# A change to a kernel

A Trainium2 kernel in raw Bass. Each change is traced through the code before it is run; then its result is given, and at the end why.

## The inputs

From the reference program:

~~~python
kernel_name = 'mk_perceiver_d1_seqx_r4_75c85e'
~~~

The reference program's inputs, by name, type and shape:

~~~text
x: float32 [2, 64, 256]
ctx_1024: float32 [2, 1024, 256]
L0_xattn_Wq: float32 [256, 256]
L0_xattn_Wk: float32 [256, 256]
L0_xattn_Wv: float32 [256, 256]
L0_xattn_gru_wih: float32 [768, 256]
L0_xattn_gru_whh: float32 [768, 256]
L0_xattn_gru_bih: float32 [768]
L0_xattn_gru_bhh: float32 [768]
L0_xattn_slot_norm_w: float32 [256]
L0_xattn_input_norm_w: float32 [256]
L0_ffn_Wg: float32 [256, 8]
L0_ffn_bg: float32 [8]
L0_ffn_W1: float32 [8, 256, 1024]
L0_ffn_b1: float32 [8, 1024]
L0_ffn_W2: float32 [8, 1024, 256]
L0_ffn_b2: float32 [8, 256]
L0_ffn_gamma: float32 [256]
L0_ffn_beta: float32 [256]
~~~

## The kernel

This version passes the check below.

~~~python
from contextlib import ExitStack
import concourse.bass as bass
from concourse import mybir
F32 = mybir.dt.float32
I32 = mybir.dt.int32
U32 = mybir.dt.uint32
ALU = mybir.AluOpType
ACT = mybir.ActivationFunctionType
AX_X = mybir.AxisListType.X
P = 128
RSQRT_SEED = float(0x5F3759DF - (1 << 22) - (1 << 31))
PI = 3.1415927410125732
class Steps:
    def __init__(self, sem):
        self.sem, self.base, self.local, self.turn, self.per_turn = sem, 0, 0, None, 0
    def after(self, instruction):
        instruction.then_inc(self.sem, 1)
        self.local += 1
        return self.local
    def count(self, local):
        if self.turn is None:
            return self.base + local
        return self.turn * self.per_turn + (self.base + local)
    def enter(self, turn, per_turn):
        self.base, self.local, self.turn, self.per_turn = self.base + self.local, 0, turn, per_turn
    def leave(self, turns):
        assert self.local == self.per_turn, (self.local, self.per_turn)
        self.base, self.local, self.turn = self.base + turns * self.per_turn, 0, None
def perceiver_layer(nc, x, ctx, attn_w, gru_w, expert_w, cols, rows, b2, out):
    B, M, D = ctx.shape
    T = x.shape[0]
    K = T // B
    C = D // P
    E = expert_w.shape[0]
    MT = M // P
    FC = (expert_w.shape[2] // (2 * C)) // P
    FF = FC * P
    G = 3 * C
    TURNS = 3
    HEADS = 16
    DK = D // HEADS
    RMS_EPS, SUM_EPS, LN_EPS, GATE_EPS = 1e-6, 1e-6, 1e-5, 1e-8
    SCALE = float(D) ** -0.5
    assert T == P and B == 2 and C == 2
    W_SLOT, W_IN = 0, C
    B_IH = 2 * C
    B_HH = B_IH + G
    B1 = B_HH + G
    WG = B1 + E * FC
    NCOLS = WG + C * E
    R_IN, R_BG, R_GAMMA, R_BETA = 0, D, D + E, 2 * D + E
    NROWS = 3 * D + E
    assert cols.shape[1] == NCOLS and rows.shape[1] == NROWS
    with ExitStack() as stack:
        def sb(name, shape, dt=F32):
            return stack.enter_context(nc.sbuf_tensor(name, shape, dt))
        def sem(name):
            return stack.enter_context(nc.semaphore(name))
        bank = [None] * 8
        scores_ps = stack.enter_context(nc.psum_tensor("scores_ps", [P, MT, B, T], F32))
        gates_ps = stack.enter_context(nc.psum_tensor("gates_ps", [P, 4 * C, T], F32))
        for i in range(4):
            bank[i] = scores_ps[:, i * MT // 4:(i + 1) * MT // 4, :, :].rearrange("p t b k -> p (t b k)")
        for i in range(2):
            bank[4 + i] = gates_ps[:, i * 2 * C:(i + 1) * 2 * C, :].rearrange("p g k -> p (g k)")
        for i in (6, 7):
            bank[i] = stack.enter_context(nc.psum_tensor(f"bank{i}", [P, 512], F32))[:, :]
        def inside(area):
            at = [0]
            def place(shape):
                n = 1
                for k in shape[1:]:
                    n *= k
                assert at[0] + n <= area.shape[1]
                view = area[:, at[0]:at[0] + n]
                at[0] += n
                if len(shape) == 3:
                    view = view.rearrange("p (a b) -> p a b", a=shape[1])
                return view
            return place
        w1w2 = sb("w1w2", [P, E, 2 * C * FF])
        ctx_n = sb("ctx_n", [P, B, MT, D + 1])
        ctx_t = sb("ctx_t", [P, C, B * M])
        aw = sb("aw", [P, 3, C, D])
        gw = sb("gw", [P, 2, C, G * P])
        w_qk = sb("w_qk", [P, C, D])
        w_vi = sb("w_vi", [P, C, G * P])
        colv = sb("colv", [P, NCOLS])
        rowv = sb("rowv", [P, NROWS])
        b2s = sb("b2s", [E, D])
        xs = sb("xs", [P, D])
        xn = sb("xn", [P, D])
        ident = sb("ident", [P, P])
        ones = sb("ones", [P, P])
        same_batch = sb("same_batch", [P, P])
        same_slot = sb("same_slot", [P, P])
        slots = sb("slots", [P, C, T])
        attn = sb("attn", [P, MT, B, K])
        mx = sb("mx", [P, MT, B])
        den = sb("den", [P, MT, B])
        loop_tile = inside(aw[:, :, :, :].rearrange("p w c d -> p (w c d)"))
        sq = loop_tile([P, C, T])
        q_t = loop_tile([P, C, T])
        rz = loop_tile([P, 2 * C, T])
        hh = loop_tile([P, C, T])
        hq = loop_tile([P, C, T])
        rh = sb("rh", [P, C, T])
        nn = sb("nn", [P, C, T])
        u_n = sb("u_n", [P, D])
        u_t = sb("u_t", [P, C, T])
        rs_v = sb("rs_v", [P, T])
        rs_y = sb("rs_y", [P, T])
        rs_a = sb("rs_a", [P, T])
        c_v = sb("c_v", [P, 1])
        c_inv = sb("c_inv", [P, 1])
        b_rz = sb("b_rz", [P, 2 * C])
        b_hn = sb("b_hn", [P, C])
        ms = sb("ms", [P, B, MT])
        ms_v = sb("ms_v", [P, MT])
        ms_y = sb("ms_y", [P, MT])
        ms_a = sb("ms_a", [P, MT])
        r_ctx = sb("r_ctx", [P, B, MT])
        st6 = sb("st6", [P, 6])
        mv = sb("mv", [P, 2])
        s_v = sb("s_v", [P, 1])
        s_y = sb("s_y", [P, 1])
        s_a = sb("s_a", [P, 1])
        rstd = sb("rstd", [P, 1])
        later = inside(ctx_t[:, :, :].rearrange("p c m -> p (c m)"))
        x1 = later([P, D])
        red = later([P, DK])
        m_t = sb("m_t", [DK, P])
        ang = later([P, P])
        mixw = later([P, P])
        row_sum = sb("row_sum", [P, 1])
        row_inv = sb("row_inv", [P, 1])
        x2 = later([P, D])
        xf_t = later([P, C, T])
        gl = later([P, E])
        g8 = later([P, 8])
        gneg = later([P, 1])
        gsum = later([P, 1])
        ginv = later([P, 1])
        gtop = later([P, 8])
        gix = sb("gix", [P, 8], U32)
        gixf = later([P, 8])
        iota = sb("iota", [P, E])
        pick = later([P, 2, E])
        cw = later([P, E])
        cw_t = sb("cw_t", [E, P])
        h_t = later([P, 4, T])
        acc = later([P, D])
        fin = later([P, D])
        x_in, cols_in, rows_in, b2_in = sem("x_in"), sem("cols_in"), sem("rows_in"), sem("b2_in")
        aw_in, wih_in, whh_in = sem("aw_in"), sem("wih_in"), sem("whh_in")
        ctx_in = [[sem(f"ctx_in{b}_{h}") for h in range(2)] for b in range(B)]
        expert_in = [sem(f"expert_in{e}") for e in range(E)]
        out_done = sem("out_done")
        pool_step, consts_ready = sem("pool_step"), sem("consts_ready")
        vec_step = sem("vec_step")
        ln_ready = sem("ln_ready")
        ctx_sq = sem("ctx_sq")
        r_ready = sem("r_ready")
        ctx_n_act, ctx_n_vec = sem("ctx_n_act"), sem("ctx_n_vec")
        pair_t = sem("pair_t")
        pair_act, pair_vec = sem("pair_act"), sem("pair_vec")
        x_t = sem("x_t")
        w_qk_done, w_vi_done = sem("w_qk_done"), sem("w_vi_done")
        w_qk_out = sem("w_qk_out")
        w_vi_vec, w_vi_act = sem("w_vi_vec"), sem("w_vi_act")
        slots_ready = sem("slots_ready")
        sq_ready = sem("sq_ready")
        ssq_ready = sem("ssq_ready")
        q_raw = sem("q_raw")
        gh_ready = sem("gh_ready")
        q_ready = sem("q_ready")
        scores_ready = sem("scores_ready")
        shifted = sem("shifted")
        exp_ready = sem("exp_ready")
        attn_ready = sem("attn_ready")
        u_raw = sem("u_raw")
        u_n_ready = sem("u_n_ready")
        u_turned = sem("u_turned")
        u_ready = sem("u_ready")
        gx_ready = sem("gx_ready")
        r_gate = sem("r_gate")
        z_gate = sem("z_gate")
        n_pre = sem("n_pre")
        n_ready = sem("n_ready")
        slots_back = sem("slots_back")
        red_ready, m_raw, m_ready, ang_raw = sem("red_ready"), sem("m_raw"), sem("m_ready"), sem("ang_raw")
        ang_ready, sin_ready, sin2_ready, mix_exp, mix_ready = (
            sem("ang_ready"), sem("sin_ready"), sem("sin2_ready"), sem("mix_exp"), sem("mix_ready"))
        mixed = sem("mixed")
        xf_ready = sem("xf_ready")
        gate_raw, gate_ready, gate_exp, cw_ready, cw_turned, cw_t_ready, bias2 = (
            sem("gate_raw"), sem("gate_ready"), sem("gate_exp"), sem("cw_ready"), sem("cw_turned"),
            sem("cw_t_ready"), sem("bias2"))
        hidden, gelu_done, down_done, y_ready, y_folded = (
            sem("hidden"), sem("gelu_done"), sem("down_done"), sem("y_ready"), sem("y_folded"))
        fin_ready = sem("fin_ready")
        r_ps = bank[6][:, 0:C * T].rearrange("p (c k) -> p c k", c=C)
        q_ps = bank[6][:, C * T:2 * C * T].rearrange("p (c k) -> p c k", c=C)
        z_ps = gates_ps[:, 0:C, :]
        hn_ps = gates_ps[:, 2 * C:3 * C, :]
        xn_ps = gates_ps[:, 3 * C:4 * C, :]
        u_ps = bank[7][:, 0:D + 1]
        ut_ps = bank[7][:, 0:C * T].rearrange("p (c k) -> p c k", c=C)
        ssq_ps = bank[7][:, 512 - T:512]
        GROUPS = 4
        GT = MT // GROUPS
        def group(tile, g):
            return tile[:, g * GT:(g + 1) * GT]
        def own_scores(g):
            v = group(scores_ps, g).rearrange("p t b (h k) -> p t (b h) k", h=B)
            return v[:, :, 0:B * B:B + 1, :]
        pair_banks = [4, 5, 7]
        PAIRS = B * MT // 2
        def context_tile(b, t):
            return ctx_n[:, b, t, 0:D].rearrange("p (c m) -> p c m", c=C)
        def squares_at(b, t):
            o = (b * MT + t) * P
            return ctx_t[:, :, o:o + P]
        def pair_act_count(j):
            return j // 2 + 1
        def pair_vec_count(j):
            return (j + 1) // 2
        block = stack.enter_context(nc.Block())
        @block.sync
        def _(sp):
            sp.dma_start(xs[:, :], x[:, :]).then_inc(x_in, 16)
            sp.dma_start(colv[:, :], cols[:, :]).then_inc(cols_in, 16)
            sp.dma_start(aw[:, :, :, :], attn_w[:, :, :, :]).then_inc(aw_in, 16)
            def load_context(b):
                src = ctx[b].rearrange("(p t) d -> p t d", t=MT)
                for h in range(2):
                    part = slice(h * MT // 2, (h + 1) * MT // 2)
                    sp.dma_start(ctx_n[:, b, part, 0:D], src[:, part, :]).then_inc(ctx_in[b][h], 16)
            load_context(0)
            sp.dma_start(gw[:, 0, :, :], gru_w[:, 0, :, :]).then_inc(wih_in, 16)
            load_context(1)
            sp.dma_start(gw[:, 1, :, :], gru_w[:, 1, :, :]).then_inc(whh_in, 16)
            sp.dma_start(rowv[:, :], rows.to_broadcast([P, NROWS])).then_inc(rows_in, 16)
            sp.dma_start(b2s[:, :], b2[:, :]).then_inc(b2_in, 16)
            for e in range(E):
                sp.dma_start(w1w2[:, e, :], expert_w[e]).then_inc(expert_in[e], 16)
            sp.wait_ge(fin_ready, 1)
            sp.dma_start(out[:, :], fin[:, :]).then_inc(out_done, 16)
            sp.wait_ge(out_done, 16)
        @block.gpsimd
        def _(pool):
            def diagonal(m, base):
                return pool.affine_select(out=m[:, :], in_=m[:, :], compare_op=ALU.not_equal, fill=1.0,
                                          base=base, pattern=[[-1, P]], channel_multiplier=1)
            pool.memset(ident[:, :], 0.0).then_inc(pool_step, 1)
            pool.wait_ge(pool_step, 1)
            diagonal(ident, 0).then_inc(consts_ready, 1)
            pool.memset(ones[:, :], 1.0).then_inc(consts_ready, 1)
            pool.memset(ctx_n[:, :, :, D:D + 1], 1.0).then_inc(consts_ready, 1)
            pool.memset(same_batch[:, :], 0.0).then_inc(pool_step, 1)
            pool.memset(same_slot[:, :], 0.0).then_inc(pool_step, 1)
            pool.wait_ge(pool_step, 3)
            for b in range(B):
                pool.memset(same_batch[b * K:(b + 1) * K, b * K:(b + 1) * K], 1.0).then_inc(consts_ready, 1)
            pool.wait_ge(consts_ready, 3 + B)
            for i, base in enumerate((0, K, -K)):
                diagonal(same_slot, base).then_inc(pool_step, 1)
                pool.wait_ge(pool_step, 4 + i)
            pool.iota(iota[:, :], pattern=[[1, E]], base=0, channel_multiplier=0,
                      allow_small_or_imprecise_dtypes=True).then_inc(consts_ready, 1)
        CONSTS = 3 + B + 1
        @block.scalar
        def _(act):
            for b in range(B):
                for t in range(1, MT, 2):
                    act.wait_ge(ctx_in[b][t * 2 // MT], 16)
                    last = act.activation(squares_at(b, t), context_tile(b, t), ACT.Square,
                                          accum_out=ms[:, b, t:t + 1])
                last.then_inc(ctx_sq, 1)
                act.wait_ge(r_ready, b + 1)
                for t in range(1, MT, 2):
                    act.activation(ctx_n[:, b, t, 0:D], ctx_n[:, b, t, 0:D], ACT.Copy,
                                   scale=r_ctx[:, b, t:t + 1]).then_inc(ctx_n_act, 1)
                for j in range(b * MT // 2, (b + 1) * MT // 2, 2):
                    act.wait_ge(pair_t, j + 1)
                    src = bank[pair_banks[j % 3]].rearrange("p (c m) -> p c m", c=C)
                    act.activation(ctx_t[:, :, j * 2 * P:(j + 1) * 2 * P], src, ACT.Copy).then_inc(pair_act, 1)
                if b == 0:
                    act.wait_ge(w_vi_done, 1)
                    act.wait_ge(cols_in, 16)
                    act.activation(w_vi[:, 0, :], scores_ps[:, 0:3, :, :].rearrange("p t b k -> p (t b k)"),
                                   ACT.Copy, scale=colv[:, W_IN:W_IN + 1]).then_inc(w_vi_act, 1)
            with act.Fori(0, TURNS) as turn:
                for c in range(C):
                    act.wait_ge(slots_ready, turn * C + (c + 1))
                    act.activation(sq[:, c, :], slots[:, c, :], ACT.Square).then_inc(sq_ready, 1)
                for g in range(GROUPS):
                    act.wait_ge(shifted, turn * GROUPS + (g + 1))
                    act.activation(group(attn, g), group(attn, g), ACT.Exp).then_inc(exp_ready, 1)
                act.wait_ge(gx_ready, turn * 3 + 1)
                for c in range(C):
                    last = act.activation(rz[:, c, :], r_ps[:, c, :], ACT.Tanh, scale=0.5, bias=b_rz[:, c:c + 1])
                last.then_inc(r_gate, 1)
                act.wait_ge(n_pre, turn + 1)
                act.activation(nn[:, :, :], nn[:, :, :], ACT.Tanh).then_inc(n_ready, 1)
                act.wait_ge(gx_ready, turn * 3 + 3)
                for c in range(C):
                    act.activation(rz[:, C + c, :], z_ps[:, c, :], ACT.Tanh, scale=0.5,
                                   bias=b_rz[:, C + c:C + c + 1]).then_inc(z_gate, 1)
            act.wait_ge(ang_ready, 1)
            act.activation(ang[:, :], ang[:, :], ACT.Sin, scale=0.5).then_inc(sin_ready, 1)
            act.wait_ge(sin2_ready, 1)
            act.activation(mixw[:, :], mixw[:, :], ACT.Exp).then_inc(mix_exp, 1)
            act.wait_ge(gate_ready, 1)
            act.activation(gl[:, :], gl[:, :], ACT.Exp, bias=gneg[:, 0:1], accum_out=gsum[:, 0:1])\
               .then_inc(gate_exp, 1)
            for n in range(E * FC):
                act.wait_ge(hidden, n + 1)
                if n >= 4:
                    act.wait_ge(down_done, n - 3)
                act.activation(h_t[:, n % 4, :], bank[n % 4][:, 0:T], ACT.Gelu,
                               bias=colv[:, B1 + n:B1 + n + 1]).then_inc(gelu_done, 1)
        @block.tensor
        def _(pe):
            pe.wait_ge(consts_ready, 3)
            pe.wait_ge(ln_ready, 1)
            for c in range(C):
                last = pe.transpose(q_ps[:, c, :], xn[:, c * P:(c + 1) * P], ident[:, :])
            last.then_inc(x_t, 1)
            pe.wait_ge(aw_in, 16)
            for i in range(C):
                for c in range(C):
                    last = pe.matmul(bank[3][:, i * D:(i + 1) * D], aw[:, 0, c, i * P:(i + 1) * P],
                                     aw[:, 1, c, :], start=(c == 0), stop=(c == C - 1))
            last.then_inc(w_qk_done, 1)
            def turn_pair(j):
                b, t = divmod(2 * j, MT)
                pe.wait_ge(ctx_n_vec, b * MT // 2 + t // 2 + 1)
                pe.wait_ge(ctx_n_act, b * MT // 2 + t // 2 + 1)
                if j >= 3:
                    if (j - 3) % 2:
                        pe.wait_ge(pair_vec, pair_vec_count(j - 3))
                    else:
                        pe.wait_ge(pair_act, pair_act_count(j - 3))
                for c in range(C):
                    for k in range(2):
                        o = (2 * c + k) * P
                        last = pe.transpose(bank[pair_banks[j % 3]][:, o:o + P],
                                            ctx_n[:, b, t + k, c * P:(c + 1) * P], ident[:, :])
                last.then_inc(pair_t, 1)
            pe.wait_ge(wih_in, 16)
            for i in range(C):
                for o, g0, g1 in ((0, 0, 2 * C), (2 * C, 2 * C, G)) if i == 0 else ((0, 0, C), (C, C, G)):
                    at = i * G + o
                    dst = bank[at * P // 512][:, at * P % 512:at * P % 512 + (g1 - g0) * P]
                    for c in range(C):
                        last = pe.matmul(dst, aw[:, 2, c, i * P:(i + 1) * P], gw[:, 0, c, g0 * P:g1 * P],
                                         start=(c == 0), stop=(c == C - 1))
                last.then_inc(w_vi_done, 1)
            for j in range(PAIRS):
                turn_pair(j)
            pe.wait_ge(w_qk_out, 1)
            pe.wait_ge(whh_in, 16)
            pe.wait_ge(pair_act, PAIRS // 2)
            pe.wait_ge(pair_vec, PAIRS // 2)
            with pe.Fori(0, TURNS) as turn:
                def hidden_gate(gate, dst):
                    for i in range(C):
                        g = gate * C + i
                        for c in range(C):
                            last = pe.matmul(dst[:, i, :], gw[:, 1, c, g * P:(g + 1) * P], slots[:, c, :],
                                             start=(i == 0 and c == 0), stop=False, skip_group_check=True)
                    return last
                pe.wait_ge(slots_ready, (turn + 1) * C)
                hidden_gate(0, r_ps)
                pe.wait_ge(sq_ready, (turn + 1) * C)
                for c in range(C):
                    last = pe.matmul(ssq_ps, ones[:, :], sq[:, c, :], start=(c == 0), stop=(c == C - 1))
                last.then_inc(ssq_ready, 1)
                for i in range(C):
                    for c in range(C):
                        last = pe.matmul(q_ps[:, i, :], w_qk[:, c, i * P:(i + 1) * P], slots[:, c, :],
                                         start=False, stop=(c == C - 1), skip_group_check=True)
                last.then_inc(q_raw, 1)
                hidden_gate(2, hn_ps).then_inc(gh_ready, 1)
                hidden_gate(1, z_ps)
                pe.wait_ge(w_vi_act, 1)
                pe.wait_ge(w_vi_vec, 1)
                pe.wait_ge(q_ready, turn + 1)
                for g in range(GROUPS):
                    for t in range(g * GT, (g + 1) * GT):
                        for b in range(B):
                            for c in range(C):
                                o = (b * MT + t) * P
                                last = pe.matmul(scores_ps[:, t, b, :], ctx_t[:, c, o:o + P], q_t[:, c, :],
                                                 start=(c == 0), stop=(c == C - 1))
                    last.then_inc(scores_ready, 1)
                for g in range(GROUPS):
                    pe.wait_ge(attn_ready, turn * GROUPS + (g + 1))
                    for t in range(g * GT, (g + 1) * GT):
                        for b in range(B):
                            last = pe.matmul(u_ps[b * K:(b + 1) * K, :], attn[:, t, b, :], ctx_n[:, b, t, :],
                                             start=(t == 0), stop=(t == MT - 1))
                last.then_inc(u_raw, 1)
                pe.wait_ge(u_n_ready, turn + 1)
                for c in range(C):
                    last = pe.transpose(ut_ps[:, c, :], u_n[:, c * P:(c + 1) * P], ident[:, :])
                last.then_inc(u_turned, 1)
                pe.wait_ge(u_ready, turn + 1)
                for gate, dst in ((0, r_ps), (2, xn_ps), (1, z_ps)):
                    for i in range(C):
                        g = gate * C + i
                        for c in range(C):
                            last = pe.matmul(dst[:, i, :], w_vi[:, c, g * P:(g + 1) * P], u_t[:, c, :],
                                             start=False, stop=(c == C - 1), skip_group_check=True)
                    last.then_inc(gx_ready, 1)
            pe.wait_ge(slots_ready, (TURNS + 1) * C)
            for c in range(C):
                last = pe.transpose(bank[6][:, c * P:(c + 1) * P], slots[:, c, :], ident[:, :])
            last.then_inc(slots_back, 1)
            pe.wait_ge(consts_ready, CONSTS)
            pe.wait_ge(red_ready, 1)
            pe.matmul(bank[7][0:DK, 0:P], red[:, :], same_slot[:, :], start=True, stop=True).then_inc(m_raw, 1)
            pe.wait_ge(m_ready, 1)
            pe.matmul(bank[7][:, P:2 * P], m_t[:, :], m_t[:, :], start=True, stop=True).then_inc(ang_raw, 1)
            pe.wait_ge(mix_ready, 1)
            pe.matmul(bank[6][:, 0:D], mixw[:, :], xn[:, :], start=True, stop=True).then_inc(mixed, 1)
            pe.wait_ge(ln_ready, 3)
            for c in range(C):
                last = pe.transpose(bank[7][:, c * T:(c + 1) * T], xn[:, c * P:(c + 1) * P], ident[:, :])
            last.then_inc(x_t, 1)
            pe.wait_ge(xf_ready, 1)
            for c in range(C):
                last = pe.matmul(bank[6][:, 0:E], xf_t[:, c, :], colv[:, WG + c * E:WG + (c + 1) * E],
                                 start=(c == 0), stop=(c == C - 1))
            last.then_inc(gate_raw, 1)
            def up(n):
                e, f = divmod(n, FC)
                if f == 0:
                    pe.wait_ge(expert_in[e], 16)
                if n >= 4:
                    pe.wait_ge(gelu_done, n - 3)
                for c in range(C):
                    last = pe.matmul(bank[n % 4][:, 0:T], w1w2[:, e, c * FF + f * P:c * FF + (f + 1) * P],
                                     xf_t[:, c, :], start=(c == 0), stop=(c == C - 1))
                last.then_inc(hidden, 1)
            def down(n):
                e, f = divmod(n, FC)
                pe.wait_ge(gelu_done, n + 1)
                if f == 0 and e >= 2:
                    pe.wait_ge(y_folded, e - 1)
                o = C * FF + f * D
                last = pe.matmul(bank[4 + e % 2][:, 0:D], h_t[:, n % 4, :], w1w2[:, e, o:o + D],
                                 start=(f == 0), stop=(f == FC - 1))
                last.then_inc(down_done, 1)
            LAG = 2
            for n in range(E * FC + LAG):
                if n < E * FC:
                    up(n)
                if n >= LAG:
                    down(n - LAG)
                if n == 6:
                    pe.wait_ge(cw_ready, 1)
                    pe.transpose(bank[7][0:E, 256:256 + P], cw[:, :], ident[:, :]).then_inc(cw_turned, 1)
                if n == 8:
                    pe.wait_ge(cw_t_ready, 1)
                    pe.wait_ge(b2_in, 16)
                    pe.matmul(bank[6][:, 256:256 + D], cw_t[:, :], b2s[:, :], start=True, stop=True)\
                      .then_inc(bias2, 1)
        @block.vector
        def _(dve):
            steps = Steps(vec_step)
            def step(instruction):
                dve.wait_ge(vec_step, steps.count(steps.after(instruction)))
            def rsqrt(mean, scale, eps, v, y, a, result):
                step(dve.tensor_scalar(v, mean, 0.5 * scale, 0.5 * eps, ALU.mult, ALU.add))
                step(dve.tensor_scalar(y.bitcast(I32), v.bitcast(I32), -0.5, RSQRT_SEED, ALU.mult, ALU.add))
                for n in range(3):
                    to = result if n == 2 else y
                    if v.shape[1] == 1:
                        step(dve.tensor_scalar(a, y, y, v, ALU.mult, ALU.mult))
                        step(dve.tensor_scalar(to, a, 1.5, y, ALU.subtract, ALU.mult))
                    else:
                        step(dve.tensor_tensor(a, y, y, ALU.mult))
                        step(dve.tensor_tensor(a, a, v, ALU.mult))
                        step(dve.scalar_tensor_tensor(out=to, in0=a, scalar=1.5, in1=y,
                                                      op0=ALU.subtract, op1=ALU.mult))
            def layernorm_stats(src):
                step(dve.bn_stats(st6[:, :], src))
                step(dve.bn_aggr(mv[:, :], st6[:, :]))
                rsqrt(mv[:, 1:2], 1.0, LN_EPS, s_v[:, :], s_y[:, :], s_a[:, :], rstd[:, :])
            def layernorm(dst, src):
                layernorm_stats(src)
                return dve.tensor_scalar(dst, src, mv[:, 0:1], rstd[:, 0:1], ALU.subtract, ALU.mult)
            dve.wait_ge(x_in, 16)
            layernorm(xn[:, :], xs[:, :]).then_inc(ln_ready, 1)
            dve.wait_ge(cols_in, 16)
            step(dve.tensor_tensor(b_rz[:, :], colv[:, B_IH:B_IH + 2 * C], colv[:, B_HH:B_HH + 2 * C], ALU.add))
            dve.tensor_scalar(b_rz[:, :], b_rz[:, :], 0.5, None, ALU.mult)
            dve.tensor_scalar(b_hn[:, :], colv[:, B_HH + 2 * C:B_HH + G], 0.5, None, ALU.mult)
            dve.wait_ge(x_t, 1)
            dve.tensor_copy(slots[:, :, :], q_ps).then_inc(slots_ready, C)
            def context_rms(b):
                for t in range(0, MT, 2):
                    dve.wait_ge(ctx_in[b][t * 2 // MT], 16)
                    last = dve.tensor_tensor_reduce(squares_at(b, t), context_tile(b, t), context_tile(b, t), 1.0, 0.0,
                                                    ALU.mult, ALU.add, ms[:, b, t:t + 1])
                step(last)
                dve.wait_ge(ctx_sq, b + 1)
                rsqrt(ms[:, b, :], 1.0 / D, RMS_EPS, ms_v[:, :], ms_y[:, :], ms_a[:, :], ms_a[:, :])
                dve.tensor_copy(r_ctx[:, b, :], ms_a[:, :]).then_inc(r_ready, 1)
                dve.wait_ge(r_ready, b + 1)
                for t in range(0, MT, 2):
                    dve.tensor_scalar(ctx_n[:, b, t, 0:D], ctx_n[:, b, t, 0:D], r_ctx[:, b, t:t + 1], None,
                                      ALU.mult).then_inc(ctx_n_vec, 1)
            def copy_pairs(b):
                for j in range(b * MT // 2 + 1, (b + 1) * MT // 2, 2):
                    dve.wait_ge(pair_t, j + 1)
                    src = bank[pair_banks[j % 3]].rearrange("p (c m) -> p c m", c=C)
                    dve.tensor_copy(ctx_t[:, :, j * 2 * P:(j + 1) * 2 * P], src).then_inc(pair_vec, 1)
            context_rms(0)
            context_rms(1)
            dve.wait_ge(w_vi_done, C)
            dve.tensor_scalar(w_vi[:, 1, :], scores_ps[:, 3:6, :, :].rearrange("p t b k -> p (t b k)"),
                              colv[:, W_IN + 1:W_IN + 2], None, ALU.mult).then_inc(w_vi_vec, 1)
            copy_pairs(0)
            copy_pairs(1)
            dve.wait_ge(w_qk_done, 1)
            dve.wait_ge(rows_in, 16)
            for i in range(C):
                last = dve.scalar_tensor_tensor(
                    out=w_qk[:, i, :], in0=bank[3][:, i * D:(i + 1) * D],
                    scalar=colv[:, W_SLOT + i:W_SLOT + i + 1], in1=rowv[:, R_IN:R_IN + D],
                    op0=ALU.mult, op1=ALU.mult)
            last.then_inc(w_qk_out, 1)
            def per_chunk(col):
                return col.unsqueeze(2).to_broadcast([P, C, T])
            def per_slot(tile):
                return tile.unsqueeze(3).to_broadcast([P, GT, B, K])
            def shift_scores(g, turn):
                mine = own_scores(g)
                dve.wait_ge(scores_ready, turn * GROUPS + (g + 1))
                step(dve.tensor_reduce(group(mx, g), mine, AX_X, ALU.max))
                dve.tensor_tensor(group(attn, g), mine, per_slot(group(mx, g)), ALU.subtract).then_inc(shifted, 1)
            def normalise(g, turn):
                dve.wait_ge(exp_ready, turn * GROUPS + (g + 1))
                step(dve.tensor_reduce(group(den, g), group(attn, g), AX_X, ALU.add))
                step(dve.reciprocal(group(den, g), group(den, g)))
                dve.tensor_tensor(group(attn, g), group(attn, g), per_slot(group(den, g)), ALU.mult)\
                   .then_inc(attn_ready, 1)
            with dve.Fori(0, TURNS) as turn:
                steps.enter(turn, STEPS_PER_TURN)
                dve.wait_ge(ssq_ready, turn + 1)
                rsqrt(ssq_ps, 1.0 / D, RMS_EPS, rs_v[:, :], rs_y[:, :], rs_a[:, :], rs_a[:, :])
                dve.wait_ge(q_raw, turn + 1)
                dve.scalar_tensor_tensor(out=q_t[:, :, :], in0=q_ps, scalar=SCALE,
                                         in1=rs_a[:, :].unsqueeze(1).to_broadcast([P, C, T]),
                                         op0=ALU.mult, op1=ALU.mult).then_inc(q_ready, 1)
                dve.wait_ge(gh_ready, turn + 1)
                step(dve.scalar_tensor_tensor(out=hh[:, :, :], in0=hn_ps, scalar=0.5,
                                              in1=per_chunk(b_hn[:, :]), op0=ALU.mult, op1=ALU.add))
                step(dve.tensor_tensor(hq[:, :, :], hh[:, :, :], per_chunk(colv[:, B_IH + 2 * C:B_IH + G]), ALU.add))
                for g in range(GROUPS):
                    shift_scores(g, turn)
                    if g >= 1:
                        normalise(g - 1, turn)
                normalise(GROUPS - 1, turn)
                dve.wait_ge(u_raw, turn + 1)
                step(dve.tensor_scalar(c_v[:, :], u_ps[:, D:D + 1], SUM_EPS, None, ALU.add))
                step(dve.reciprocal(c_inv[:, :], c_v[:, :]))
                dve.tensor_scalar(u_n[:, :], u_ps[:, 0:D], c_inv[:, 0:1], None, ALU.mult).then_inc(u_n_ready, 1)
                dve.wait_ge(u_turned, turn + 1)
                dve.tensor_copy(u_t[:, :, :], ut_ps).then_inc(u_ready, 1)
                dve.wait_ge(r_gate, turn + 1)
                step(dve.tensor_tensor(rh[:, :, :], rz[:, 0:C, :], hh[:, :, :], ALU.mult))
                dve.wait_ge(gx_ready, turn * 3 + 2)
                step(dve.tensor_tensor(nn[:, :, :], xn_ps, hq[:, :, :], ALU.add))
                dve.tensor_tensor(nn[:, :, :], nn[:, :, :], rh[:, :, :], ALU.add).then_inc(n_pre, 1)
                dve.wait_ge(n_ready, turn + 1)
                step(dve.tensor_tensor(hh[:, :, :], slots[:, :, :], nn[:, :, :], ALU.subtract))
                for c in range(C):
                    dve.wait_ge(z_gate, turn * C + (c + 1))
                    last = dve.scalar_tensor_tensor(out=hh[:, c, :], in0=rz[:, C + c, :], scalar=1.0,
                                                    in1=hh[:, c, :], op0=ALU.add, op1=ALU.mult)
                    steps.after(last)
                for c in range(C):
                    dve.wait_ge(vec_step, steps.count(steps.local - C + 1 + c))
                    dve.scalar_tensor_tensor(out=slots[:, c, :], in0=hh[:, c, :], scalar=0.5, in1=nn[:, c, :],
                                             op0=ALU.mult, op1=ALU.add).then_inc(slots_ready, 1)
            steps.leave(TURNS)
            dve.wait_ge(slots_back, 1)
            step(dve.tensor_tensor(x1[:, :], bank[6][:, 0:D], xs[:, :], ALU.add))
            step(layernorm(xn[:, :], x1[:, :]))
            dve.tensor_reduce(red[:, :], xn[:, :].rearrange("p (h k) -> p k h", h=HEADS), AX_X, ALU.add)\
               .then_inc(red_ready, 1)
            dve.wait_ge(m_raw, 1)
            dve.tensor_scalar(m_t[:, :], bank[7][0:DK, 0:P], 1.0 / (B * HEADS), None, ALU.mult).then_inc(m_ready, 1)
            dve.wait_ge(ang_raw, 1)
            dve.tensor_scalar(ang[:, :], bank[7][:, P:2 * P], PI, -PI, ALU.min, ALU.max).then_inc(ang_ready, 1)
            dve.wait_ge(sin_ready, 1)
            dve.tensor_tensor(mixw[:, :], ang[:, :], ang[:, :], ALU.mult).then_inc(sin2_ready, 1)
            dve.wait_ge(consts_ready, CONSTS)
            dve.wait_ge(mix_exp, 1)
            dve.tensor_tensor_reduce(mixw[:, :], mixw[:, :], same_batch[:, :], 1.0, 0.0, ALU.mult, ALU.add,
                                     row_sum[:, :]).then_inc(mix_ready, 1)
            dve.wait_ge(mix_ready, 1)
            step(dve.reciprocal(row_inv[:, :], row_sum[:, :]))
            dve.wait_ge(mixed, 1)
            step(dve.scalar_tensor_tensor(out=x2[:, :], in0=bank[6][:, 0:D], scalar=row_inv[:, 0:1],
                                          in1=x1[:, :], op0=ALU.mult, op1=ALU.add))
            layernorm(xn[:, :], x2[:, :]).then_inc(ln_ready, 2)
            dve.wait_ge(x_t, 2)
            dve.tensor_copy(xf_t[:, :, :], bank[7][:, 0:C * T].rearrange("p (c k) -> p c k", c=C))\
               .then_inc(xf_ready, 1)
            dve.wait_ge(gate_raw, 1)
            step(dve.tensor_tensor(gl[:, :], bank[6][:, 0:E], rowv[:, R_BG:R_BG + E], ALU.add))
            dve.tensor_reduce(gneg[:, :], gl[:, :], AX_X, ALU.max, negate=True).then_inc(gate_ready, 1)
            dve.wait_ge(gate_exp, 1)
            step(dve.reciprocal(ginv[:, :], gsum[:, :]))
            step(dve.tensor_scalar(gl[:, :], gl[:, :], ginv[:, 0:1], None, ALU.mult))
            step(dve.max(g8[:, :], gl[:, :]))
            step(dve.max_index(gix[:, :], g8[:, :], gl[:, :]))
            step(dve.tensor_copy(gixf[:, :], gix[:, :]))
            step(dve.tensor_scalar(gtop[:, 0:1], g8[:, 0:1], g8[:, 1:2], GATE_EPS, ALU.add, ALU.add))
            step(dve.reciprocal(gtop[:, 1:2], gtop[:, 0:1]))
            step(dve.tensor_scalar(gtop[:, 2:4], g8[:, 0:2], gtop[:, 1:2], None, ALU.mult))
            for i in range(2):
                step(dve.tensor_scalar(pick[:, i, :], iota[:, :], gixf[:, i:i + 1], gtop[:, 2 + i:3 + i],
                                       ALU.is_equal, ALU.mult))
            dve.tensor_tensor(cw[:, :], pick[:, 0, :], pick[:, 1, :], ALU.add).then_inc(cw_ready, 1)
            dve.wait_ge(cw_turned, 1)
            dve.tensor_copy(cw_t[:, :], bank[7][0:E, 256:256 + P]).then_inc(cw_t_ready, 1)
            dve.wait_ge(bias2, 1)
            dve.tensor_tensor(x2[:, :], x2[:, :], rowv[:, R_BETA:R_BETA + D], ALU.add)
            step(dve.tensor_copy(acc[:, :], bank[6][:, 256:256 + D]))
            dve.wait_ge(cw_ready, 1)
            for e in range(E):
                dve.wait_ge(down_done, FC * (e + 1))
                dve.scalar_tensor_tensor(out=acc[:, :], in0=bank[4 + e % 2][:, 0:D], scalar=cw[:, e:e + 1],
                                         in1=acc[:, :], op0=ALU.mult, op1=ALU.add).then_inc(y_folded, 1)
                dve.wait_ge(y_folded, e + 1)
            step(dve.bn_stats(st6[:, :], acc[:, :]))
            step(dve.bn_aggr(mv[:, :], st6[:, :]))
            dve.scalar_tensor_tensor(out=acc[:, :], in0=acc[:, :], scalar=mv[:, 0:1], in1=rowv[:, R_GAMMA:R_GAMMA + D],
                                     op0=ALU.subtract, op1=ALU.mult)
            rsqrt(mv[:, 1:2], 1.0, LN_EPS, s_v[:, :], s_y[:, :], s_a[:, :], rstd[:, :])
            dve.scalar_tensor_tensor(out=fin[:, :], in0=acc[:, :], scalar=rstd[:, 0:1], in1=x2[:, :],
                                     op0=ALU.mult, op1=ALU.add).then_inc(fin_ready, 1)
STEPS_PER_TURN = 32
def kernel(**inputs):
    import numpy as np
    import concourse.bacc as bacc
    from concourse.bass_utils import run_bass_kernel_spmd
    a = {k: np.asarray(v) for k, v in inputs.items()}
    B, K, D = a["x"].shape
    C = D // P
    E = a["L0_ffn_Wg"].shape[1]
    FF = a["L0_ffn_W1"].shape[2]
    def chunked(w):
        return w.reshape(-1, P, w.shape[-1]).transpose(1, 0, 2)
    def column(v):
        return v.reshape(-1, P).T
    x = a["x"].reshape(B * K, D)
    attn_w = np.stack([chunked(a[f"L0_xattn_W{n}"]) for n in "qkv"], axis=1)
    gru_w = np.stack([chunked(a[f"L0_xattn_gru_w{n}h"].T) for n in "ih"], axis=1)
    w1 = a["L0_ffn_W1"].reshape(E, C, P, FF).transpose(0, 2, 1, 3).reshape(E, P, C * FF)
    w2 = a["L0_ffn_W2"].reshape(E, FF // P, P, D).transpose(0, 2, 1, 3).reshape(E, P, C * FF)
    expert_w = np.concatenate([w1, w2], axis=2)
    cols = np.concatenate(
        [column(a["L0_xattn_slot_norm_w"]), column(a["L0_xattn_input_norm_w"]), column(a["L0_xattn_gru_bih"]),
         column(a["L0_xattn_gru_bhh"]), column(a["L0_ffn_b1"].reshape(-1)),
         chunked(a["L0_ffn_Wg"]).reshape(P, C * E)], axis=1)
    rows = np.concatenate([a["L0_xattn_input_norm_w"], a["L0_ffn_bg"], a["L0_ffn_gamma"], a["L0_ffn_beta"]])[None]
    arrays = {"in_x": x, "in_ctx": a["ctx_1024"], "in_attn_w": attn_w, "in_gru_w": gru_w,
              "in_expert_w": expert_w, "in_cols": cols, "in_rows": rows, "in_b2": a["L0_ffn_b2"]}
    arrays = {k: np.ascontiguousarray(v) for k, v in arrays.items()}
    nc = bacc.Bacc("TRN2", target_bir_lowering=False, num_devices=1)
    args = [nc.dram_tensor(n, v.shape, mybir.dt.from_np(v.dtype), kind="ExternalInput").ap()
            for n, v in arrays.items()]
    out = nc.dram_tensor("out", x.shape, F32, kind="ExternalOutput").ap()
    perceiver_layer(nc, *args, out)
    r = run_bass_kernel_spmd(nc, [arrays], core_ids=[0])
    return r.results[0]["out"].reshape(B, K, D)
~~~

## The check

Each version is built for the chip and then run in the instruction-level simulator with its race detector on. The run must end, and the outputs must be finite and agree with the reference within bounds. A version can fail by a data race, a semaphore race, a deadlock, NaN or inf, wrong values, a read of memory that it has not written, or a refusal by the build. The simulator fills memory that was never written with NaN and refuses most reads of bytes that still belong to an earlier tile. The race detector takes semaphore waits and drains, with what follows from them, as order. Queue order serves between TensorE's matmuls and transposes, except in the row-tile case below; on another engine it does not order a compute instruction's write after an earlier compute instruction's read, whatever the distance. It also counts as data races, when nothing orders them, two engines on one PSUM bank and 32-partition quadrant, reads included; two matmuls from different row tiles of one tiling mode into one bank and quadrant; and two Pool instructions in which different Q7 cores both read or both write the same 16 partitions, the cores being counted from each operand's start partition. A wait on an engine's compute instruction covers its earlier compute instructions. Most reads of SBUF or PSUM bytes last written under another tensor's name are refused, padding included.

## Change 1, to the kernel above

~~~diff
--- before.py
+++ after.py
@@ -271,25 +271,32 @@
         CONSTS = 3 + B + 1
         @block.scalar
         def _(act):
-            for b in range(B):
+            def context_squares(b):
                 for t in range(1, MT, 2):
                     act.wait_ge(ctx_in[b][t * 2 // MT], 16)
                     last = act.activation(squares_at(b, t), context_tile(b, t), ACT.Square,
                                           accum_out=ms[:, b, t:t + 1])
                 last.then_inc(ctx_sq, 1)
+            def context_scale(b):
                 act.wait_ge(r_ready, b + 1)
                 for t in range(1, MT, 2):
                     act.activation(ctx_n[:, b, t, 0:D], ctx_n[:, b, t, 0:D], ACT.Copy,
                                    scale=r_ctx[:, b, t:t + 1]).then_inc(ctx_n_act, 1)
+            def copy_pairs(b):
                 for j in range(b * MT // 2, (b + 1) * MT // 2, 2):
                     act.wait_ge(pair_t, j + 1)
                     src = bank[pair_banks[j % 3]].rearrange("p (c m) -> p c m", c=C)
                     act.activation(ctx_t[:, :, j * 2 * P:(j + 1) * 2 * P], src, ACT.Copy).then_inc(pair_act, 1)
-                if b == 0:
-                    act.wait_ge(w_vi_done, 1)
-                    act.wait_ge(cols_in, 16)
-                    act.activation(w_vi[:, 0, :], scores_ps[:, 0:3, :, :].rearrange("p t b k -> p (t b k)"),
-                                   ACT.Copy, scale=colv[:, W_IN:W_IN + 1]).then_inc(w_vi_act, 1)
+            context_squares(0)
+            context_scale(0)
+            context_squares(1)
+            copy_pairs(0)
+            context_scale(1)
+            copy_pairs(1)
+            act.wait_ge(w_vi_done, 1)
+            act.wait_ge(cols_in, 16)
+            act.activation(w_vi[:, 0, :], scores_ps[:, 0:3, :, :].rearrange("p t b k -> p (t b k)"),
+                           ACT.Copy, scale=colv[:, W_IN:W_IN + 1]).then_inc(w_vi_act, 1)
             with act.Fori(0, TURNS) as turn:
                 for c in range(C):
                     act.wait_ge(slots_ready, turn * C + (c + 1))
@@ -348,21 +355,22 @@
                         last = pe.transpose(bank[pair_banks[j % 3]][:, o:o + P],
                                             ctx_n[:, b, t + k, c * P:(c + 1) * P], ident[:, :])
                 last.then_inc(pair_t, 1)
-            pe.wait_ge(wih_in, 16)
-            for i in range(C):
-                for o, g0, g1 in ((0, 0, 2 * C), (2 * C, 2 * C, G)) if i == 0 else ((0, 0, C), (C, C, G)):
-                    at = i * G + o
-                    dst = bank[at * P // 512][:, at * P % 512:at * P % 512 + (g1 - g0) * P]
+            def combine(i):
+                for g0, g1 in ((0, 2 * C), (2 * C, G)) if i == 0 else ((0, C), (C, G)):
+                    at = (i * G + g0) * P
+                    dst = bank[at // 512][:, at % 512:at % 512 + (g1 - g0) * P]
                     for c in range(C):
                         last = pe.matmul(dst, aw[:, 2, c, i * P:(i + 1) * P], gw[:, 0, c, g0 * P:g1 * P],
                                          start=(c == 0), stop=(c == C - 1))
                 last.then_inc(w_vi_done, 1)
-            for j in range(PAIRS):
+            pe.wait_ge(wih_in, 16)
+            combine(0)
+            for j in range(PAIRS // 2):
                 turn_pair(j)
-            pe.wait_ge(w_qk_out, 1)
+            combine(1)
+            for j in range(PAIRS // 2, PAIRS):
+                turn_pair(j)
             pe.wait_ge(whh_in, 16)
-            pe.wait_ge(pair_act, PAIRS // 2)
-            pe.wait_ge(pair_vec, PAIRS // 2)
             with pe.Fori(0, TURNS) as turn:
                 def hidden_gate(gate, dst):
                     for i in range(C):
@@ -373,10 +381,13 @@
                     return last
                 pe.wait_ge(slots_ready, (turn + 1) * C)
                 hidden_gate(0, r_ps)
+                pe.wait_ge(pair_act, PAIRS // 2)
+                pe.wait_ge(pair_vec, PAIRS // 2)
                 pe.wait_ge(sq_ready, (turn + 1) * C)
                 for c in range(C):
                     last = pe.matmul(ssq_ps, ones[:, :], sq[:, c, :], start=(c == 0), stop=(c == C - 1))
                 last.then_inc(ssq_ready, 1)
+                pe.wait_ge(w_qk_out, 1)
                 for i in range(C):
                     for c in range(C):
                         last = pe.matmul(q_ps[:, i, :], w_qk[:, c, i * P:(i + 1) * P], slots[:, c, :],
@@ -472,19 +483,31 @@
             steps = Steps(vec_step)
             def step(instruction):
                 dve.wait_ge(vec_step, steps.count(steps.after(instruction)))
-            def rsqrt(mean, scale, eps, v, y, a, result):
-                step(dve.tensor_scalar(v, mean, 0.5 * scale, 0.5 * eps, ALU.mult, ALU.add))
-                step(dve.tensor_scalar(y.bitcast(I32), v.bitcast(I32), -0.5, RSQRT_SEED, ALU.mult, ALU.add))
+            def rsqrt(mean, scale, eps, v, y, a, result, signals=None, meanwhile=()):
+                meanwhile = list(meanwhile)
+                def newton_step(instruction):
+                    n = steps.after(instruction)
+                    if meanwhile:
+                        meanwhile.pop(0)()
+                    dve.wait_ge(vec_step, steps.count(n))
+                newton_step(dve.tensor_scalar(v, mean, 0.5 * scale, 0.5 * eps, ALU.mult, ALU.add))
+                newton_step(dve.tensor_scalar(y.bitcast(I32), v.bitcast(I32), -0.5, RSQRT_SEED, ALU.mult, ALU.add))
                 for n in range(3):
+                    if v.shape[1] == 1:
+                        newton_step(dve.tensor_scalar(a, y, y, v, ALU.mult, ALU.mult))
+                    else:
+                        newton_step(dve.tensor_tensor(a, y, y, ALU.mult))
+                        newton_step(dve.tensor_tensor(a, a, v, ALU.mult))
                     to = result if n == 2 else y
                     if v.shape[1] == 1:
-                        step(dve.tensor_scalar(a, y, y, v, ALU.mult, ALU.mult))
-                        step(dve.tensor_scalar(to, a, 1.5, y, ALU.subtract, ALU.mult))
+                        last = dve.tensor_scalar(to, a, 1.5, y, ALU.subtract, ALU.mult)
                     else:
-                        step(dve.tensor_tensor(a, y, y, ALU.mult))
-                        step(dve.tensor_tensor(a, a, v, ALU.mult))
-                        step(dve.scalar_tensor_tensor(out=to, in0=a, scalar=1.5, in1=y,
-                                                      op0=ALU.subtract, op1=ALU.mult))
+                        last = dve.scalar_tensor_tensor(out=to, in0=a, scalar=1.5, in1=y,
+                                                        op0=ALU.subtract, op1=ALU.mult)
+                    if n == 2 and signals is not None:
+                        last.then_inc(signals, 1)
+                    else:
+                        newton_step(last)
             def layernorm_stats(src):
                 step(dve.bn_stats(st6[:, :], src))
                 step(dve.bn_aggr(mv[:, :], st6[:, :]))
@@ -500,15 +523,17 @@
             dve.tensor_scalar(b_hn[:, :], colv[:, B_HH + 2 * C:B_HH + G], 0.5, None, ALU.mult)
             dve.wait_ge(x_t, 1)
             dve.tensor_copy(slots[:, :, :], q_ps).then_inc(slots_ready, C)
-            def context_rms(b):
+            def context_squares(b):
                 for t in range(0, MT, 2):
                     dve.wait_ge(ctx_in[b][t * 2 // MT], 16)
                     last = dve.tensor_tensor_reduce(squares_at(b, t), context_tile(b, t), context_tile(b, t), 1.0, 0.0,
                                                     ALU.mult, ALU.add, ms[:, b, t:t + 1])
-                step(last)
+                return steps.after(last)
+            def context_scale(b, squares):
+                dve.wait_ge(vec_step, squares)
                 dve.wait_ge(ctx_sq, b + 1)
-                rsqrt(ms[:, b, :], 1.0 / D, RMS_EPS, ms_v[:, :], ms_y[:, :], ms_a[:, :], ms_a[:, :])
-                dve.tensor_copy(r_ctx[:, b, :], ms_a[:, :]).then_inc(r_ready, 1)
+                rsqrt(ms[:, b, :], 1.0 / D, RMS_EPS, ms_v[:, :], ms_y[:, :], ms_a[:, :], r_ctx[:, b, :],
+                      signals=r_ready)
                 dve.wait_ge(r_ready, b + 1)
                 for t in range(0, MT, 2):
                     dve.tensor_scalar(ctx_n[:, b, t, 0:D], ctx_n[:, b, t, 0:D], r_ctx[:, b, t:t + 1], None,
@@ -518,12 +543,10 @@
                     dve.wait_ge(pair_t, j + 1)
                     src = bank[pair_banks[j % 3]].rearrange("p (c m) -> p c m", c=C)
                     dve.tensor_copy(ctx_t[:, :, j * 2 * P:(j + 1) * 2 * P], src).then_inc(pair_vec, 1)
-            context_rms(0)
-            context_rms(1)
-            dve.wait_ge(w_vi_done, C)
-            dve.tensor_scalar(w_vi[:, 1, :], scores_ps[:, 3:6, :, :].rearrange("p t b k -> p (t b k)"),
-                              colv[:, W_IN + 1:W_IN + 2], None, ALU.mult).then_inc(w_vi_vec, 1)
+            context_scale(0, context_squares(0))
+            squares = context_squares(1)
             copy_pairs(0)
+            context_scale(1, squares)
             copy_pairs(1)
             dve.wait_ge(w_qk_done, 1)
             dve.wait_ge(rows_in, 16)
@@ -533,6 +556,10 @@
                     scalar=colv[:, W_SLOT + i:W_SLOT + i + 1], in1=rowv[:, R_IN:R_IN + D],
                     op0=ALU.mult, op1=ALU.mult)
             last.then_inc(w_qk_out, 1)
+            dve.wait_ge(w_vi_done, C)
+            dve.wait_ge(w_vi_act, 1)
+            dve.tensor_scalar(w_vi[:, 1, :], scores_ps[:, 3:6, :, :].rearrange("p t b k -> p (t b k)"),
+                              colv[:, W_IN + 1:W_IN + 2], None, ALU.mult).then_inc(w_vi_vec, 1)
             def per_chunk(col):
                 return col.unsqueeze(2).to_broadcast([P, C, T])
             def per_slot(tile):
~~~

### Trace

1. The hunks in order.
- ACT: the per-batch loop becomes `context_squares`, `context_scale`, `copy_pairs`, called 0, 0, squares 1, pairs 0, scale 1, pairs 1. The `w_vi[:, 0, :]` copy comes last (banks 0 and 1).
- PE: `combine(i)` with new index arithmetic. `combine(1)` moves between pairs 3 and 4.
- PE: the `w_qk_out`, `pair_act` and `pair_vec` waits move into the Fori body.
- DVE: `rsqrt` gains `signals` and `meanwhile`.
- DVE: `context_rms` is split, and its result goes straight to `r_ctx`.
- DVE: new call order. The `w_vi[:, 1, :]` scaling moves after `w_qk` and gains `wait_ge(w_vi_act, 1)`.

2. Sizes: D=256, C=2, G=6, MT=8, B=2, K=64, T=128, PAIRS=8. `scores_ps` holds 2048 fp32 columns, banks 0 to 3. Pair banks for j=0..7 are 4,5,7,4,5,7,4,5.

3. Do `combine` indices still match the readers? For i=0, g0=0 gives at=0, bank 0 columns 0..511; g0=4 gives at=512, bank 1 columns 0..255. For i=1, g0=0 gives at=768, bank 1 columns 256..511; g0=2 gives at=1024, bank 2, whole. ACT reads t 0:3, columns 0..767; DVE reads t 3:6, columns 768..1535. They match. Each dst stays in one bank. The second group's `start` in bank 1 clears bits there, but the group at 0..255 is already complete and the PSUM page says only bits are cleared, not data.

4. Does the ACT read of bank 1 meet `combine(1)` writing bank 1? ACT waits only `w_vi_done >= 1`, which `combine(0)` satisfies, so that wait alone would leave a conflict. Before it, ACT runs `copy_pairs(1)`, which waits `pair_t >= 5` and `>= 7`. `turn_pair(4)` follows `combine(1)` on PE, and a wait on its last transpose covers the earlier matmuls. `act.wait_ge(pair_t, j + 1)` at j=6 orders the read.

5. Do ACT and DVE read bank 1 together? DVE waits `w_vi_act >= 1` first, so its read follows ACT's. The DVE `w_qk` read uses bank 3 while ACT uses 0 and 1. PE next writes banks 0..3 at the scores, after `w_vi_act`, `w_vi_vec` and `w_qk_out`.

6. Deadlock walk.
- ACT: squares(0) gives ctx_sq=1. DVE: squares(0), wait ctx_sq 1, r_ready=1, four `ctx_n_vec`. ACT gives four `ctx_n_act`, then squares(1), ctx_sq=2.
- PE: `combine(0)`, pairs 0,1,2 need counts 1,2,3. Pair 3 needs counts 4 and `pair_act >= 1`, from ACT's copy of j=0.
- DVE: squares(1), then copies j=1,3 on pair_t 2 and 4. Then scale(1): ctx_sq 2 is already given before ACT's copies. r_ready=2 follows, and ACT, done with j=2 on pair_t 3, scales batch 1.
- PE: `combine(1)`; pair 4 needs count 5 and pair_vec 1; pair 5 needs 6 and pair_act 2; pair 6 needs 7 and pair_vec 2; pair 7 needs 8 and pair_act 3, from ACT's j=4 on pair_t 5.
- DVE then copies j=5,7, and ACT copies j=6. Both final counts are 4 = PAIRS//2.
- DVE's wait on `w_vi_act` needs only ACT, which by then needs nothing further from DVE. No cycle appears.

7. Do squares and transposed context overlap in `ctx_t`? Batch 1 squares occupy columns 1024..2047; batch 0 pair copies occupy 0..1023. Running squares(1) before or beside `copy_pairs(0)` is disjoint. A copy over the other engine's squares, such as ACT j=0 over DVE's columns 0..127, waits `pair_t`, behind PE's `ctx_n_vec` and `ctx_n_act` waits. For j=5, counts of 6 on both come after squares(1) on both engines.

8. Is the scaling write ordered after the squares' read of the same `ctx_n` tile? On DVE, `dve.wait_ge(vec_step, squares)` covers its own reads. On ACT, r_ready 2 follows DVE's wait for ctx_sq 2, which is on ACT's last square. The deferred `squares` count stays correct because `copy_pairs(0)` does not increment `vec_step`, and only DVE increments it.

9. `rsqrt` with `signals`: for `[P, 8]` the sequence is two set-up steps, then a, a, to, three times. The last writes `r_ctx[:, b, :]` and increments `r_ready`, not `vec_step`, and `steps.local` does not advance, so counts agree. `dve.wait_ge(r_ready, b + 1)` precedes DVE's pointer-scalar reads, and also orders the second call's writes to `ms_v`, `ms_y`, `ms_a` after the first call's reads. With batch 1's ms columns, ACT and DVE write `ms[:, 1, :]` while `ms[:, 0, :]` is read: other bytes.

10. Does the Fori step count hold? Without `signals`, the wide rsqrt still has 2+9=11 steps. Then 2 for hh and hq, 4 maxima, 8 in normalise, 2 for c_v and c_inv, 1 rh, 1 nn, 1 hh, 2 in the z loop: 32, equal to `STEPS_PER_TURN`. `meanwhile` is an empty list, so nothing is popped. The `[P, 1]` path keeps its order.

11. The PE waits inside the loop. Before them, `hidden_gate(0, r_ps)` writes bank 6 only. The last non-PE use of bank 6 was DVE's copy of `q_ps`, covered by `slots_ready >= 2`; `whh_in` is still waited above. `ssq_ps` in bank 7 (pairs 2 and 5) comes after `pair_act` and `pair_vec` 4. `hn_ps` in bank 5 and `z_ps` in bank 4 come later still. `w_qk` is first read after `w_qk_out`. `ctx_t` is read in scores, also later. On later turns these constant waits hold at once.

12. `sq`, `q_t`, `rz`, `hh` and `hq` lie inside `aw`, which the later `combine(1)` still reads. ACT's first `sq` write comes after its pair_t 7 wait, which covers `combine(1)` and the w_qk matmuls. DVE's first `q_t` write follows `q_raw`. The views carry `aw`'s own name, so no foreign-name read arises.

13. Operands: `r_ctx` as an fp32 output, and the PSUM reads with one PSUM input each, are legal on VectorE. `cols_in` and `rows_in` are waited before colv and rowv are used. Values are unchanged, since the removed copy only moved `ms_a` to `r_ctx`.

14. Weighing: no open fault remains. The riskiest new access is ACT's read of bank 1 under the weak `w_vi_done >= 1`; the `pair_t` wait at j=6 in `copy_pairs(1)` closes it. Next is the `aw` reuse by `sq`, closed by the same wait. The forecast is a pass.

Verdict before the run: it passes the check (chance of passing: 93 in 100).

### Result

The version passed the check.

## Why change 1 passed

A near version failed with a data race:

~~~text
PsumBankConflict: PSUM bank conflict (core 0): DVE READ(scores_ps) and the earlier Activation READ(scores_ps) both use PSUM bank 1, partitions 0-31, and nothing orders them: the earlier instruction is Activation instruction #21 and engine DVE is only synchronized with Activation instructions through #19.
Prior Instruction I-140 : ACT Activation wait:S[cols_in]>=16 out=[dt.float32@w_vi_set:[[1536, 128], [1, 768]]] in=[dt.float32@scores_ps_set:[[2048, 128], [1, 768]], 0, dt.float32@colv_set+2:[[96, 128], [1, 1]], 0] func=ActivationFunctionType.Copy  update:S[w_vi_act]++1
[cut]
~~~

From that version to this one:

~~~diff
--- before.py
+++ after.py
@@ -558,4 +558,5 @@
             last.then_inc(w_qk_out, 1)
             dve.wait_ge(w_vi_done, C)
+            dve.wait_ge(w_vi_act, 1)
             dve.tensor_scalar(w_vi[:, 1, :], scores_ps[:, 3:6, :, :].rearrange("p t b k -> p (t b k)"),
                               colv[:, W_IN + 1:W_IN + 2], None, ALU.mult).then_inc(w_vi_vec, 1)
~~~

The tightest place is PSUM bank 1, which both scaling copies of `w_vi` read. ACT reads `scores_ps[:, 0:3, :, :]`. With B·T = 256 columns per t, that is columns 0 to 767: bank 0 and the first half of bank 1. DVE reads `scores_ps[:, 3:6, :, :]`, columns 768 to 1535: the rest of bank 1 and all of bank 2. The columns are disjoint, but the bank and all four quadrants are shared. The check counts two engines there as a race, reads included, and the PSUM page reports that two colliding reads raise `PSUM_COLLISION` on trn2.

The version orders them with `dve.wait_ge(w_vi_act, 1)`, placed before the DVE instruction; `w_vi_act` is incremented by the ACT copy itself.

The near version lacks only that line. Its message names exactly this pair: a DVE read of `scores_ps` and the earlier ACT read, the one that updates `w_vi_act`, in bank 1, with DVE synchronized with ACT only through #19 while the copy is #21. The other waits before the DVE read, such as `w_vi_done`, do not cover that ACT copy.

PE's writes to bank 1 are kept off ACT's read by `act.wait_ge(pair_t, j + 1)` at j=6, since `combine(1)` precedes pair 4 in PE order.

The trace in hindsight. The forecast was right. Step 5 decided it: "DVE waits `w_vi_act >= 1` first, so its read follows ACT's". The last step ranked another access, ACT's read against PE's `combine(1)`, as riskiest; step 4 closes that one soundly.

Step 10 counts correctly: 11 + 2 + 4 + 8 + 2 + 1 + 1 + 1 + 2 = 32, equal to `STEPS_PER_TURN`.

The pass agrees with steps 6 and 12 on deadlock and on the reuse of `aw`.

To carry over. When a reordering moves two engines' reads of one PSUM tensor, work out the bank of each slice, and where a bank and quadrant are shared look for semaphore waits or drains from which it follows that the other engine's own instruction is complete, even if the columns are disjoint and both only read.
